# A change to a kernel

A Trainium2 kernel in Tile. Each change is traced through the code before it is run; then its result is given, and at the end why.

## The inputs

From the reference program:

~~~python
kernel_name = 'mk_xattn_seq_d1_seqx_r4_c0c116'
~~~

The reference program's inputs, by name, type and shape:

~~~text
x: float32 [64, 256, 320]
ctx_2048: float32 [64, 77, 512]
fside_Bx4x4_0: float32 [64, 4, 4]
L0_xattn_w_q: float32 [320, 320]
L0_xattn_w_k: float32 [512, 320]
L0_xattn_w_v: float32 [512, 320]
L0_xattn_w_k_ip: float32 [512, 320]
L0_xattn_w_v_ip: float32 [512, 320]
L0_xattn_w_out: float32 [320, 320]
L0_xattn_b_out: float32 [320]
~~~

## The kernel

This version passes the check below.

~~~python
from contextlib import ExitStack
import numpy as np
import concourse.bass as bass
import concourse.tile as tile
from concourse import mybir
from concourse._compat import with_exitstack
F32 = mybir.dt.float32
F16 = mybir.dt.float16
AF = mybir.ActivationFunctionType
ALU = mybir.AluOpType
AX = mybir.AxisListType
PSUM = bass.MemoryType.PSUM
DRAM = bass.MemoryType.DRAM
B, S, D, C = 64, 256, 320, 512
TXT, IPN, H, DH = 69, 8, 20, 16
KEYS = TXT + IPN
NB = 4
NCH = B // NB
NCH_RUN = NCH
TOK = NB * S
NQT = TOK // 128
NTR = 7
GH = [6, 6, 8]
GR = [96, 96, 128]
G0 = [0, 6, 12]
PADR = 32
NEG_RAW = 40000.0
SW = 64.0
SV = 256.0
def _consts():
    m = np.zeros((128, 32), np.float32)
    r = np.arange(128)
    a = ((r < 32) | ((r >= 64) & (r < 80))) & (r < 96)
    m[:, 0] = a
    m[:, 1] = (~a) & (r < 96)
    m[:, 2] = r >= 59
    m[:, 3] = (r >= 51) & (r < 59)
    m[:, 4] = (r >= 32) & (r < 40)
    m[:, 5] = (r >= 11) & (r < 48)
    m[:, 6] = r < 32
    for j in range(8):
        m[:, 8 + j] = r // 16 == j
    m[0, 16] = 1.0
    m[1, 17] = 1.0
    kc = np.zeros((9, 3, 128), np.float16)
    kc[0, 0, 59:128] = -1
    kc[1, 0, 51:59] = -1
    kc[2, 0, 0:32] = -1
    kc[3, 0, 32:40] = -1
    kc[0, 1, 11:48] = -1
    kc[2, 1, 59:128] = -1
    kc[3, 1, 51:59] = -1
    kc[2, 2, 11:48] = -1
    ind = np.zeros((5, 8), np.float16)
    ind[0, 0:4] = 1
    for j in range(4):
        ind[1 + j, 4 + j] = 1
    kc[4:, 0, 51:59] = ind
    kc[4:, 0, 32:40] = ind
    kc[4:, 1, 51:59] = ind
    ipind = np.tile(ind, (1, H))
    ones = np.zeros((128, 7), np.float16)
    ones[51:59, 0] = 1
    ones[59:128, 1] = 1
    ones[32:40, 2] = 1
    ones[0:32, 3] = 1
    ones[11:48, 4] = 1
    ones[51:59, 5] = 1
    ones[59:128, 6] = 1
    return m, kc, ipind, ones, np.eye(128, dtype=np.float16)
@with_exitstack
def body(ctx, tc, xT, xn, cT, cI, wq, wk, wv, wki, wvi, wo, bo, bb, gx, gy, cm, kc, ipind, onc, idn, out):
    nc = tc.nc
    V, A, P, T, SY = nc.vector, nc.scalar, nc.gpsimd, nc.tensor, nc.sync
    cp = ctx.enter_context(tc.tile_pool(name="cp", bufs=1))
    dr = ctx.enter_context(tc.tile_pool(name="dr", bufs=2, space=DRAM))
    dr1 = ctx.enter_context(tc.tile_pool(name="dr1", bufs=1, space=DRAM))
    ps_m = ctx.enter_context(tc.tile_pool(name="ps_m", bufs=2, space=PSUM))
    ps_1 = ctx.enter_context(tc.tile_pool(name="ps_1", bufs=2, space=PSUM))
    ps_2 = ctx.enter_context(tc.tile_pool(name="ps_2", bufs=2, space=PSUM))
    ps_a = ctx.enter_context(tc.tile_pool(name="ps_a", bufs=2, space=PSUM))
    def mm(name):
        return ps_m.tile([128, 512], F32, tag="mm", name=name)
    def split(dst_h, dst_l, src, scale):
        A.activation(dst_h, src, AF.Copy, scale=scale)
        V.scalar_tensor_tensor(dst_l, src, scale, dst_h, ALU.mult, ALU.subtract)
    CM = cp.tile([128, 32], F32, name="CM")
    SY.dma_start(CM, cm)
    IDN = cp.tile([128, 128], F16, name="IDN")
    SY.dma_start(IDN, idn)
    IPI = cp.tile([5, 160], F16, name="IPI")
    SY.dma_start(IPI, ipind)
    ONC = cp.tile([128, 7], F16, name="ONC")
    SY.dma_start(ONC, onc)
    ONE2 = cp.tile([2, 128], F16, name="ONE2")
    V.memset(ONE2, 1.0)
    mA, mB, mT0, m51, m32, mT1, _ = (CM[:, j : j + 1] for j in range(7))
    WQH = cp.tile([128, 3, 320], F16, name="WQH")
    WQL = cp.tile([128, 3, 320], F16, name="WQL")
    WKH = cp.tile([128, 4, 320], F16, name="WKH")
    WKL = cp.tile([128, 4, 320], F16, name="WKL")
    WVH = cp.tile([128, 4, 336], F16, name="WVH")
    WVL = cp.tile([128, 4, 336], F16, name="WVL")
    WOH = cp.tile([128, 5, 320], F16, name="WOH")
    WOL = cp.tile([128, 3, 320], F16, name="WOL")
    pw = tc.tile_pool(name="pw", bufs=2)
    pwl = pw.__enter__()
    def load_w(src, h, l, scale):
        n = h.shape[1] * h.shape[2]
        f = pwl.tile([128, 1600], F32, tag="wload", name=f"wl{nc.next_id()}")
        f = f[:, :n].rearrange("p (k n) -> p k n", n=h.shape[2])
        SY.dma_start(f, src)
        A.activation(h, f, AF.Copy, scale=scale)
        k = l.shape[1]
        V.scalar_tensor_tensor(l, f[:, :k], scale, h[:, :k], ALU.mult, ALU.subtract)
    load_w(wq, WQH, WQL, SW)
    load_w(wk, WKH, WKL, SW)
    load_w(wv, WVH, WVL, SV)
    load_w(wo, WOH, WOL, SV)
    BF = cp.tile([2, 320], F32, name="BF")
    SY.dma_start(BF, bo)
    BH = cp.tile([2, 320], F16, name="BH")
    BL = cp.tile([2, 320], F16, name="BL")
    BS = cp.tile([2, 320], F16, name="BS")
    split(BH, BL, BF, SV)
    V.tensor_scalar(BH, BH, CM[0:2, 16:17], None, ALU.mult)
    V.scalar_tensor_tensor(BS, BL, CM[0:2, 17:18], BH, ALU.mult, ALU.add)
    MKD = dr1.tile([5, B, S], F16, name="MKD")
    bbt = cp.tile([B, 16], F32, name="bbt")
    SY.dma_start(bbt, bb)
    with tc.tile_pool(name="pmask", bufs=1) as pm:
        gxt = pm.tile([B, S], F32, name="gxt")
        SY.dma_start(gxt, gx)
        gyt = pm.tile([B, S], F32, name="gyt")
        SY.dma_start(gyt, gy)
        ins = pm.tile([B, 4, S], F32, name="ins")
        t1 = pm.tile([B, S], F32, name="t1")
        mk = pm.tile([B, 5, S], F16, name="mk")
        for j in range(4):
            V.tensor_scalar(t1, gxt, bbt[:, 4 * j : 4 * j + 1], None, ALU.is_ge)
            V.scalar_tensor_tensor(t1, gxt, bbt[:, 4 * j + 2 : 4 * j + 3], t1, ALU.is_le, ALU.mult)
            V.scalar_tensor_tensor(t1, gyt, bbt[:, 4 * j + 1 : 4 * j + 2], t1, ALU.is_ge, ALU.mult)
            V.scalar_tensor_tensor(ins[:, j], gyt, bbt[:, 4 * j + 3 : 4 * j + 4], t1, ALU.is_le, ALU.mult)
            V.tensor_scalar(mk[:, 1 + j], ins[:, j], 1.0, NEG_RAW, ALU.subtract, ALU.mult)
        V.tensor_tensor(t1, ins[:, 0], ins[:, 1], ALU.max)
        V.tensor_tensor(t1, ins[:, 2], t1, ALU.max)
        V.tensor_tensor(t1, ins[:, 3], t1, ALU.max)
        V.tensor_scalar(mk[:, 0], t1, -NEG_RAW, None, ALU.mult)
        SY.dma_start(MKD.rearrange("r b s -> b r s"), mk)
    KI = cp.tile([128, 3, 2, B * IPN], F16, name="KI")
    VID = dr1.tile([B * IPN, 3, 2, 112], F16, name="VID")
    with tc.tile_pool(name="pip", bufs=1) as pi:
        WIH = pi.tile([128, 4, 336], F16, name="WIH")
        WIL = pi.tile([128, 4, 336], F16, name="WIL")
        cif = pi.tile([128, 4, 512], F32, name="cif")
        SY.dma_start(cif, cI)
        cih = pi.tile([128, 4, 512], F16, name="cih")
        cil = pi.tile([128, 4, 512], F16, name="cil")
        split(cih, cil, cif, 1.0)
        load_w(wki, WIH[:, :, :320], WIL[:, :, :320], SW)
        for g in range(3):
            ps = mm(f"pki{g}")
            cs = slice(96 * g, 96 * g + GR[g])
            o = ps[: GR[g], :512]
            n = 0
            for k in range(4):
                for w, c_ in ((WIH, cih), (WIH, cil), (WIL, cih)):
                    T.matmul(o, w[:, k, cs], c_[:, k, :], start=(n == 0), stop=(n == 11))
                    n += 1
            split(KI[: GR[g], g, 0], KI[: GR[g], g, 1], o, 1.0 / SW)
        load_w(wvi, WIH, WIL, SV)
        for u in range(4):
            ps = mm(f"pvi{u}")
            o = ps[:, :336]
            n = 0
            for k in range(4):
                for w, c_ in ((WIH, cih), (WIL, cih), (WIH, cil)):
                    T.matmul(o, c_[:, k, 128 * u : 128 * u + 128], w[:, k, :], start=(n == 0), stop=(n == 11))
                    n += 1
            vt = pi.tile([128, 3, 2, 112], F16, tag="vit", name=f"vit{u}")
            o3 = o.rearrange("p (t n) -> p t n", t=3)
            split(vt[:, :, 0], vt[:, :, 1], o3, 1.0 / SV)
            SY.dma_start(VID[128 * u : 128 * u + 128], vt)
    pw.__exit__(None, None, None)
    p1 = ctx.enter_context(tc.tile_pool(name="p1", bufs=1))
    p2 = ctx.enter_context(tc.tile_pool(name="p2", bufs=2))
    p3 = ctx.enter_context(tc.tile_pool(name="p3", bufs=3))
    pp = ctx.enter_context(tc.tile_pool(name="pp", bufs=6))
    NR = 3
    KS, VE, QP = [], [], []
    for i in range(NR + 1):
        k = cp.tile([128, NB, 2, 128], F16, name=f"KS{i}")
        P.memset(k, 0.0)
        last = i == NR
        for b in range(NB):
            SY.dma_start(k[96:105, b, 0], kc[:, 0])
            SY.dma_start(k[96:105, b, 1], kc[:, 2 if last else 1])
        KS.append(k)
        v = cp.tile([128, NB, 2, 7, 17], F16, name=f"VE{i}")
        P.memset(v, 0.0)
        for b in range(NB):
            V.tensor_copy(v[:, b, 0, :, 16], ONC)
        VE.append(v)
    for i in range(NR):
        QP.append(cp.tile([128, 2, TOK], F16, name=f"QP{i}"))
    VI2 = [cp.tile([128, 2, NB, 2, 112], F16, name=f"VI{i}") for i in range(2)]
    for i in range(2):
        P.memset(VI2[i][32:64], 0.0)
    VSD = dr1.tile([PADR + B * TXT, 3, 2, 112], F16, name="VSD")
    with tc.tile_pool(name="pz", bufs=1) as pz:
        z = pz.tile([PADR, 672], F16, name="z")
        V.memset(z, 0.0)
        SY.dma_start(VSD[0:PADR].rearrange("r t h n -> r (t h n)"), z)
    qp_chunk = [-1] * NR
    class Chunk:
        pass
    def prep(c):
        st = Chunk()
        st.c = c
        st.steps = []
        steps = st.steps
        def s_load():
            st.msk = p2.tile([5, TOK], F16, tag="msk", name=f"msk{c}")
            SY.dma_start(st.msk, MKD[:, NB * c : NB * c + NB, :].rearrange("r b s -> r (b s)"))
            cf = p1.tile([128, 4, NB * TXT], F32, tag="cf", name=f"cf{c}")
            SY.dma_start(cf, cT[c])
            st.ch = p1.tile([128, 4, NB * TXT], F16, tag="ch", name=f"ch{c}")
            st.cl = p1.tile([128, 4, NB * TXT], F16, tag="cl", name=f"cl{c}")
            split(st.ch, st.cl, cf, 1.0)
        steps.append(s_load)
        st.QHL = [
            p2.tile([GR[g], 2, TOK], F16, tag=f"qhl{g}", name=f"qhl{c}_{g}") for g in range(3)
        ]
        def s_x(hf):
            xf = p1.tile([128, 3, 512], F32, tag="xf", name=f"xf{c}_{hf}")
            SY.dma_start(xf, xT[2 * c + hf])
            st.xh = p2.tile([128, 3, 512], F16, tag="xh", name=f"xh{c}_{hf}")
            st.xl = p2.tile([128, 2, 512], F16, tag="xl", name=f"xl{c}_{hf}")
            A.activation(st.xh, xf, AF.Copy)
            P.tensor_tensor(st.xl, xf[:, 0:2], st.xh[:, 0:2], ALU.subtract)
            P.tensor_tensor(st.xh[64:128, 2], xf[64:128, 2], st.xh[64:128, 2], ALU.subtract)
        def s_q(hf, g):
            ps = mm(f"pq{c}_{hf}_{g}")
            o = ps[: GR[g], :512]
            cs = slice(96 * g, 96 * g + GR[g])
            T.matmul(o, WQH[:, 0, cs], st.xh[:, 0], start=True, stop=False)
            T.matmul(o, WQL[:, 0, cs], st.xh[:, 0], start=False, stop=False)
            T.matmul(o, WQH[:, 1, cs], st.xh[:, 1], start=False, stop=False)
            T.matmul(o, WQL[:, 1, cs], st.xh[:, 1], start=False, stop=False)
            T.matmul(o, WQH[:, 0, cs], st.xl[:, 0], start=False, stop=False)
            T.matmul(o, WQH[:, 1, cs], st.xl[:, 1], start=False, stop=False)
            T.matmul(o, WQH[:, 2, cs], st.xh[:, 2], start=False, stop=False)
            T.matmul(o, WQL[0:64, 2, cs], st.xh[0:64, 2], start=False, stop=True)
            ts = slice(512 * hf, 512 * hf + 512)
            split(st.QHL[g][:, 0, ts], st.QHL[g][:, 1, ts], o, 1.0 / SW)
        def s_k(g):
            ps = mm(f"pk{c}_{g}")
            o = ps[: GR[g], : NB * TXT]
            cs = slice(96 * g, 96 * g + GR[g])
            n = 0
            for k in range(4):
                for w, c_ in ((WKH, st.ch), (WKL, st.ch), (WKH, st.cl)):
                    T.matmul(o, w[:, k, cs], c_[:, k, :], start=(n == 0), stop=(n == 11))
                    n += 1
            kh = p1.tile([GR[g], 2, NB, 85], F16, tag=f"khl{g}", name=f"khl{c}_{g}")
            o3 = o.rearrange("p (b k) -> p b k", b=NB)
            split(kh[:, 0, :, 8:77], kh[:, 1, :, 8:77], o3, 1.0 / SW)
            kin = KI[: GR[g], g, :, 32 * c : 32 * c + 32].rearrange("p l (b j) -> p l b j", b=NB)
            P.tensor_copy(kh[:, :, :, 0:8], kin)
            P.tensor_copy(kh[:, :, :, 77:85], kin)
            if g == 0:
                st.ksd = dr.tile([D, 2, NB * 85], F16, tag="ksd", name=f"ksd{c}")
                st.KB = [None] * 3
            SY.dma_start(st.ksd[96 * g : 96 * g + GR[g]], kh.rearrange("p l b k -> p l (b k)"))
            kb = p1.tile([GR[g], NB, GH[g], KEYS], F16, tag=f"kb{g}", name=f"kb{c}_{g}")
            for j in range(GH[g]):
                P.tensor_scalar(kb[:, :, j, :], kh[:, 0, :, 0:77], CM[: GR[g], 8 + j : 9 + j], None, ALU.mult)
            st.KB[g] = kb
        def s_kd():
            st.KD = p1.tile([96, 13, NB * 85], F16, tag="kd", name=f"kd{c}")
            s = st.ksd
            for d0, n, r0 in ((0, 7, 0), (7, 6, 16)):
                for l, rows in ((0, slice(0, 64, 2)), (0, slice(1, 64, 2)), (1, slice(64, 96))):
                    src = bass.AP(tensor=s.tensor, offset=s[r0:, l, 0:].offset, ap=[[2 * NB * 85, 32], [48 * 2 * NB * 85, n], [1, NB * 85]])
                    SY.dma_start(st.KD[rows, d0 : d0 + n], src)
        def s_v(u):
            ps = mm(f"pv{c}_{u}")
            o = ps[:92, :336]
            us = slice(92 * u, 92 * u + 92)
            n = 0
            for k in range(4):
                for w, c_ in ((WVH, st.ch), (WVL, st.ch), (WVH, st.cl)):
                    T.matmul(o, c_[:, k, us], w[:, k, :], start=(n == 0), stop=(n == 11))
                    n += 1
            vt = p2.tile([92, 3, 2, 112], F16, tag="vt", name=f"vt{c}_{u}")
            o3 = o.rearrange("p (t n) -> p t n", t=3)
            split(vt[:, :, 0], vt[:, :, 1], o3, 1.0 / SV)
            r0 = PADR + NB * TXT * c + 92 * u
            SY.dma_start(VSD[r0 : r0 + 92], vt)
        def s_va():
            st.VA = p1.tile([128, NB, 2, 112], F16, tag="va", name=f"va{c}")
            st.VB = p1.tile([128, NB, 2, 112], F16, tag="vb", name=f"vb{c}")
            VI = VI2[c % 2]
            R = 672
            def src(typ, key0, rows):
                off = VSD[PADR + NB * TXT * c + key0 :, typ : typ + 1, 0:, 0:].offset
                return bass.AP(tensor=VSD.tensor, offset=off, ap=[[R, rows], [TXT * R, NB], [1, 224]])
            def dst(t, r0, r1):
                return t[r0:r1].rearrange("p b l n -> p b (l n)")
            SY.dma_start(dst(st.VA, 0, 32), src(1, 37, 32))
            SY.dma_start(dst(st.VA, 32, 128), src(0, -27, 96))
            SY.dma_start(dst(st.VB, 0, 48), src(1, -11, 48))
            SY.dma_start(dst(st.VB, 48, 128), src(2, -11, 80))
            def isrc(typ):
                off = VID[NB * IPN * c :, typ : typ + 1, 0:, 0:].offset
                return bass.AP(tensor=VID.tensor, offset=off, ap=[[R, 8], [IPN * R, NB], [1, 224]])
            SY.dma_start(dst(VI[:, 0], 32, 40), isrc(1))
            SY.dma_start(dst(VI[:, 0], 51, 59), isrc(0))
            SY.dma_start(dst(VI[:, 1], 51, 59), isrc(2))
        def s_max(q):
            b = q // 2
            qs = slice(128 * q, 128 * q + 128)
            if q == 0:
                st.m16 = p2.tile([128, NQT, H, 2], F16, tag="m16", name=f"m16_{c}")
                st.mT = p2.tile([40, TOK], F16, tag="mT", name=f"mT{c}")
            l = [st.QHL[g][:, 0, qs] for g in range(3)]
            def r(g, j0, j1, k0, k1):
                return st.KB[g][:, b, j0:j1, k0:k1]
            def view(ps, h0, nh, nk):
                return ps[:, h0 * nk : (h0 + nh) * nk].rearrange("p (h k) -> p h k", k=nk)
            for i, (h0, parts) in enumerate(((0, ((0, 0, 6),)), (6, ((1, 0, 6), (2, 0, 1))), (13, ((2, 1, 8),)))):
                ps = ps_1.tile([128, 512], F32, tag="s1", name=f"s1_{c}_{q}_{i}")
                w = 0
                for g, j0, j1 in parts:
                    T.matmul(view(ps, w, j1 - j0, TXT), l[g], r(g, j0, j1, 8, 77), start=True, stop=True)
                    w += j1 - j0
                V.tensor_reduce(st.m16[:, q, h0 : h0 + w, 0], view(ps, 0, w, TXT), AX.X, ALU.max)
            ps = ps_1.tile([128, 512], F32, tag="s1", name=f"s1_{c}_{q}_i")
            for g in range(3):
                T.matmul(view(ps, G0[g], GH[g], IPN), l[g], r(g, 0, GH[g], 0, 8), start=(g == 0), stop=False, skip_group_check=True)
            T.matmul(ps[:, :160], st.msk[:, qs], IPI, start=False, stop=True, skip_group_check=True)
            V.tensor_reduce(st.m16[:, q, :, 1], view(ps, 0, H, IPN), AX.X, ALU.max)
            if q % 4 == 3:
                pt = ps_m.tile([128, 1024], F16, tag="mm", name=f"mt{c}_{q}")
                for k in range(4):
                    T.transpose(pt[:40, 128 * k : 128 * k + 128], st.m16[:, q - 3 + k].rearrange("p h t -> p (h t)"), IDN)
                A.copy(st.mT[:, 128 * (q - 3) : 128 * (q + 1)], pt[:40, :512])
        for hf in range(2):
            steps.append(lambda hf=hf: s_x(hf))
            for g in range(3):
                steps.append(lambda hf=hf, g=g: s_q(hf, g))
        for g in range(3):
            steps.append(lambda g=g: s_k(g))
        steps.append(s_kd)
        for u in range(3):
            steps.append(lambda u=u: s_v(u))
        steps.append(s_va)
        for q in range(NQT):
            steps.append(lambda q=q: s_max(q))
        return st
    ring = [0]
    def attn(st, i, fill):
        c = st.c
        last = i == NTR - 1
        r = ring[0] % NR
        ring[0] += 1
        qp = QP[r]
        ks = KS[NR if last else r]
        ve = VE[NR if last else r]
        if qp_chunk[r] != c:
            qp_chunk[r] = c
            for t in range(2):
                SY.dma_start(qp[100:105, t], st.msk)
        for t in range(1 if last else 2):
            h = 3 * i + t
            g = 2 if h >= 12 else h // 6
            r0 = 16 * (h - G0[g])
            SY.dma_start(qp[0:64, t], st.QHL[g][r0 : r0 + 32])
            SY.dma_start(qp[64:96, t], st.QHL[g][r0 : r0 + 32, 0])
            SY.dma_start(qp[96:100, t], st.mT[2 * h : 2 * h + 4])
        def kd(j):
            return st.KD[:, j].rearrange("p (b k) -> p b k", b=NB)
        P.tensor_scalar(ks[0:96, :, 0, 0:40], kd(i)[:, :, 45:85], mB[0:96], None, ALU.mult)
        P.tensor_scalar(ks[0:96, :, 0, 51:128], kd(i)[:, :, 0:77], mA[0:96], None, ALU.mult)
        if last:
            P.tensor_scalar(ks[0:96, :, 1, 11:48], kd(i)[:, :, 8:45], mB[0:96], None, ALU.mult)
        else:
            P.tensor_scalar(ks[0:96, :, 1, 11:48], kd(7 + i)[:, :, 8:45], mA[0:96], None, ALU.mult)
            P.tensor_scalar(ks[0:96, :, 1, 51:128], kd(7 + i)[:, :, 0:77], mB[0:96], None, ALU.mult)
        def vcol(t, p0, p1_):
            return t[p0:p1_, :, :, 16 * i : 16 * i + 16].rearrange("p b l n -> p (b l) n")
        def vdst(blk, p0, p1_):
            return ve[p0:p1_, :, :, blk, 0:16].rearrange("p b l n -> p (b l) n")
        P.tensor_scalar(vdst(0, 32, 64), vcol(VI2[c % 2][:, 0], 32, 64), m51[32:64], None, ALU.mult)
        P.tensor_scalar(vdst(1, 0, 128), vcol(st.VA, 0, 128), mT0, None, ALU.mult)
        P.tensor_scalar(vdst(2, 32, 64), vcol(VI2[c % 2][:, 0], 32, 64), m32[32:64], None, ALU.mult)
        P.tensor_copy(vdst(3, 0, 32), vcol(st.VA, 0, 32))
        P.tensor_scalar(vdst(4, 0, 64), vcol(st.VB, 0, 64), mT1[0:64], None, ALU.mult)
        if not last:
            P.tensor_scalar(vdst(5, 32, 64), vcol(VI2[c % 2][:, 1], 32, 64), m51[32:64], None, ALU.mult)
            P.tensor_scalar(vdst(6, 0, 128), vcol(st.VB, 0, 128), mT0, None, ALU.mult)
        nblk = 4 if last else 6
        for hf in range(2):
            pa = ps_a.tile([128, 4, 128], F32, tag="av", name=f"av{c}_{i}_{hf}")
            for bb_ in range(2):
                b = 2 * hf + bb_
                p2_ = ps_2.tile([128, 2, 256], F32, tag="s2", name=f"s2_{c}_{i}_{b}")
                cols = slice(256 * b, 256 * b + 256)
                T.matmul(p2_[:, 0], ks[0:105, b, 0], qp[0:105, 0, cols], start=True, stop=True)
                T.matmul(p2_[:, 1], ks[0:105, b, 1], qp[0:105, 0 if last else 1, cols], start=True, stop=True)
                ph = pp.tile([128, 2, 256], F16, tag="ph", name=f"ph{c}_{i}_{b}")
                pl = pp.tile([128, 2, 256], F16, tag="pl", name=f"pl{c}_{i}_{b}")
                pe = p3.tile([128, 2, 256], F32, tag="pe", name=f"pe{c}_{i}_{b}")
                A.activation(ph, p2_, AF.Exp, scale=0.25)
                A.activation(pe, p2_, AF.Exp, scale=0.25)
                V.tensor_tensor(pl, pe, ph, ALU.subtract)
                for k in range(2):
                    q = 2 * bb_ + k
                    kc_ = slice(128 * k, 128 * k + 128)
                    bsl = slice(4, 5) if last else slice(4, 7)
                    nB = 17 * (bsl.stop - bsl.start)
                    oA, oB = pa[:, q, 0:68], pa[:, q, 51 : 51 + nB]
                    first = q == 0
                    n = 0
                    for pt_, l in ((ph, 0), (ph, 1), (pl, 0)):
                        T.matmul(oA, pt_[:, 0, kc_], ve[:, b, l, 0:4].rearrange("p k n -> p (k n)"), start=(first and n == 0), stop=(n == 2), skip_group_check=True)
                        T.matmul(oB, pt_[:, 1, kc_], ve[:, b, l, bsl].rearrange("p k n -> p (k n)"), start=False, stop=(n == 2), skip_group_check=True)
                        n += 1
            pv = pa[:, :, 0 : 17 * nblk].rearrange("p q (k n) -> p q k n", n=17)
            rc = p2.tile([128, 4, 6], F32, tag="rc", name=f"rc{c}_{i}_{hf}")
            V.reciprocal(rc[:, :, :nblk], pv[:, :, :, 16])
            a2 = p2.tile([128, 4, 6, 16], F32, tag="a2", name=f"a2_{c}_{i}_{hf}")
            V.tensor_tensor(a2[:, :, :nblk], pv[:, :, :, 0:16], rc[:, :, :nblk].unsqueeze(3).to_broadcast([128, 4, nblk, 16]), ALU.mult)
            a3 = a2[:, :, :nblk].rearrange("p q (h t) n -> p q h t n", t=2)
            nh = nblk // 2
            dst = st.AS[hf][:, :, 48 * i : 48 * i + 16 * nh].rearrange("p q (h n) -> p q h n", n=16)
            P.tensor_tensor(dst, a3[:, :, :, 0], a3[:, :, :, 1], ALU.add)
            fill()
    def outp(st, hf):
        c = st.c
        b0 = NB * c + 2 * hf
        xr = p1.tile([128, 4, D], F32, tag="xr", name=f"xr{c}_{hf}")
        SY.dma_start(xr, xn[b0 : b0 + 2].rearrange("b (q p) d -> p (b q) d", p=128))
        for q in range(4):
            if q % 2 == 0:
                as_ = st.AS[hf][:, q : q + 2]
                ahl = p2.tile([128, 2, 640], F16, tag="ahl", name=f"ahl{c}_{hf}_{q}")
                A.copy(ahl[:, :, 0:320], as_)
                P.tensor_tensor(ahl[:, :, 320:640], as_, ahl[:, :, 0:320], ALU.subtract)
                ob = p2.tile([128, 2, D], F32, tag="ob", name=f"ob{c}_{hf}_{q}")
            pt = ps_m.tile([128, 1024], F16, tag="mm", name=f"at{c}_{hf}_{q}")
            for k in range(5):
                T.transpose(pt[:, 128 * k : 128 * k + 128], ahl[:, q % 2, 128 * k : 128 * k + 128], IDN)
            at = p2.tile([128, 5, 128], F16, tag="at", name=f"ats{c}_{hf}_{q}")
            A.copy(at.rearrange("p k n -> p (k n)"), pt[:, :640])
            po = mm(f"po{c}_{hf}_{q}")
            o = po[:, :D]
            T.matmul(o, ONE2, BS, start=True, stop=False)
            T.matmul(o, at[0:64, 2], WOL[0:64, 2], start=False, stop=False)
            for k in range(2):
                T.matmul(o, at[:, k], WOL[:, k], start=False, stop=False)
            for k in range(5):
                T.matmul(o, at[:, k], WOH[:, k], start=False, stop=(k == 4))
            V.scalar_tensor_tensor(ob[:, q % 2], o, 1.0 / SV, xr[:, q], ALU.mult, ALU.add)
            if q % 2 == 1:
                SY.dma_start(out[b0 + q // 2].rearrange("(q p) d -> p q d", p=128), ob)
    nxt = prep(0)
    for s in nxt.steps:
        s()
    prev = None
    for c in range(NCH_RUN):
        st = nxt
        st.AS = [p3.tile([128, 4, D], F32, tag="as", name=f"as{c}_{hf}") for hf in range(2)]
        nxt = prep(c + 1) if c + 1 < NCH_RUN else None
        todo = list(nxt.steps) if nxt else []
        if prev is not None:
            todo = [lambda p=prev: outp(p, 0), lambda p=prev: outp(p, 1)] + todo
        tot = len(todo)
        done = [0, 0]
        def fill():
            done[1] += 1
            want = -(-tot * done[1] // (2 * NTR))
            while done[0] < min(want, tot):
                todo[done[0]]()
                done[0] += 1
        for i in range(NTR):
            attn(st, i, fill)
        prev = st
    outp(prev, 0)
    outp(prev, 1)
_NAMES = ["xT", "xn", "cT", "cI", "wq", "wk", "wv", "wki", "wvi", "wo", "bo", "bb", "gx", "gy", "cm", "kc", "ipind", "onc", "idn"]
def _layout(x, ctx_2048, fside_Bx4x4_0, L0_xattn_w_q, L0_xattn_w_k, L0_xattn_w_v, L0_xattn_w_k_ip, L0_xattn_w_v_ip, L0_xattn_w_out, L0_xattn_b_out):
    import jax.numpy as jnp
    f = lambda a: np.ascontiguousarray(np.asarray(a, dtype=np.float32))
    x, ctx = f(x), f(ctx_2048)
    xt = x.reshape(B * S, D).T
    xt = np.concatenate([xt[0:256], xt[256:320], xt[256:320]], 0)
    xT = xt.reshape(3, 128, 2 * NCH, 512).transpose(2, 1, 0, 3)
    ct = ctx[:, :TXT].reshape(B * TXT, C).T
    cT = ct.reshape(4, 128, NCH, NB * TXT).transpose(2, 1, 0, 3)
    ci = ctx[:, TXT:].reshape(B * IPN, C).T
    cI = ci.reshape(4, 128, B * IPN).transpose(1, 0, 2)
    def w4(w):
        return w.reshape(4, 128, w.shape[1]).transpose(1, 0, 2)
    order = np.concatenate([np.arange(16 * h, 16 * h + 16) for t in range(3) for h in range(t, H, 3)])
    def wv_(w):
        return w4(np.concatenate([f(w)[:, order], np.zeros((C, 16), np.float32)], 1))
    w = f(L0_xattn_w_q)
    wq = np.concatenate([w[0:256], w[256:320], w[256:320]], 0).reshape(3, 128, D).transpose(1, 0, 2)
    w = f(L0_xattn_w_out)
    wo = np.concatenate([w, w], 0).reshape(5, 128, D).transpose(1, 0, 2)
    bo = np.stack([f(L0_xattn_b_out)] * 2)
    lin = np.asarray(jnp.linspace(0.0, 1.0, 16, dtype=jnp.float32))
    gx = np.tile(lin, 16)
    gy = np.repeat(lin, 16)
    cm, kc, ipind, onc, idn = _consts()
    arrs = [
        xT, x, cT, cI, wq, w4(f(L0_xattn_w_k)), wv_(L0_xattn_w_v), w4(f(L0_xattn_w_k_ip)), wv_(L0_xattn_w_v_ip), wo, bo,
        f(fside_Bx4x4_0).reshape(B, 16), np.tile(gx, (B, 1)), np.tile(gy, (B, 1)), cm, kc, ipind, onc, idn,
    ]
    return {n: np.ascontiguousarray(a) for n, a in zip(_NAMES, arrs)}
def build(arrays):
    import concourse.bacc as bacc
    nc = bacc.Bacc("TRN2", target_bir_lowering=False, num_devices=1)
    args = [nc.dram_tensor(n, a.shape, mybir.dt.from_np(a.dtype), kind="ExternalInput").ap() for n, a in arrays.items()]
    o = nc.dram_tensor("out", (B, S, D), F32, kind="ExternalOutput").ap()
    with tile.TileContext(nc) as tc:
        body(tc, *args, o)
    return nc
def kernel(**inputs):
    from concourse.bass_utils import run_bass_kernel_spmd
    arrays = _layout(**inputs)
    nc = build(arrays)
    r = run_bass_kernel_spmd(nc, [arrays], core_ids=[0])
    return r.results[0]["out"]
~~~

## The check

Each version is built for the chip and then run in the instruction-level simulator with its race detector on. The run must end, and the outputs must be finite and agree with the reference within bounds. A version can fail by a data race, a semaphore race, a deadlock, NaN or inf, wrong values, a read of memory that it has not written, or a refusal by the build. The simulator fills memory that was never written with NaN and refuses most reads of bytes that still belong to an earlier tile. Tile gives a tile its slot at its first write; tiles of one tag take their slots in the order in which the code first writes them, while other ready work may be reordered; a deadlock over slots is found when the kernel is built. The race detector takes semaphore waits and drains, with what follows from them, as order. Queue order serves between TensorE's matmuls and transposes, except in the row-tile case below; on another engine it does not order a compute instruction's write after an earlier compute instruction's read, whatever the distance. It also counts as data races, when nothing orders them, two engines on one PSUM bank and 32-partition quadrant, reads included; two matmuls from different row tiles of one tiling mode into one bank and quadrant; and two Pool instructions in which different Q7 cores both read or both write the same 16 partitions, the cores being counted from each operand's start partition. A wait on an engine's compute instruction covers its earlier compute instructions. Most reads of SBUF or PSUM bytes last written under another tensor's name are refused, padding included.

## Change 1, to the kernel above

~~~diff
--- before.py
+++ after.py
@@ -92,6 +92,8 @@
     SY.dma_start(IPI, ipind)
     ONC = cp.tile([128, 7], F16, name="ONC")
     SY.dma_start(ONC, onc)
+    HM = cp.tile([128, 8, KEYS], F16, name="HM")
+    V.tensor_copy(HM, CM[:, 8:16].unsqueeze(2).to_broadcast([128, 8, KEYS]))
     ONE2 = cp.tile([2, 128], F16, name="ONE2")
     V.memset(ONE2, 1.0)
     mA, mB, mT0, m51, m32, mT1, _ = (CM[:, j : j + 1] for j in range(7))
@@ -196,10 +198,11 @@
             SY.dma_start(k[96:105, b, 0], kc[:, 0])
             SY.dma_start(k[96:105, b, 1], kc[:, 2 if last else 1])
         KS.append(k)
-        v = cp.tile([128, NB, 2, 7, 17], F16, name=f"VE{i}")
+    for i in range(2):
+        v = cp.tile([128, NB, 2, NTR, 7, 17], F16, name=f"VE{i}")
         P.memset(v, 0.0)
         for b in range(NB):
-            V.tensor_copy(v[:, b, 0, :, 16], ONC)
+            V.tensor_copy(v[:, b, 0, :, :, 16], ONC.unsqueeze(1).to_broadcast([128, NTR, 7]))
         VE.append(v)
     for i in range(NR):
         QP.append(cp.tile([128, 2, TOK], F16, name=f"QP{i}"))
@@ -273,8 +276,13 @@
                 st.KB = [None] * 3
             SY.dma_start(st.ksd[96 * g : 96 * g + GR[g]], kh.rearrange("p l b k -> p l (b k)"))
             kb = p1.tile([GR[g], NB, GH[g], KEYS], F16, tag=f"kb{g}", name=f"kb{c}_{g}")
-            for j in range(GH[g]):
-                P.tensor_scalar(kb[:, :, j, :], kh[:, 0, :, 0:77], CM[: GR[g], 8 + j : 9 + j], None, ALU.mult)
+            n = GH[g]
+            V.tensor_tensor(
+                kb,
+                kh[:, 0, :, 0:KEYS].unsqueeze(2).to_broadcast([GR[g], NB, n, KEYS]),
+                HM[: GR[g], :n].unsqueeze(1).to_broadcast([GR[g], NB, n, KEYS]),
+                ALU.mult,
+            )
             st.KB[g] = kb
         def s_kd():
             st.KD = p1.tile([96, 13, NB * 85], F16, tag="kd", name=f"kd{c}")
@@ -317,6 +325,23 @@
             SY.dma_start(dst(VI[:, 0], 32, 40), isrc(1))
             SY.dma_start(dst(VI[:, 0], 51, 59), isrc(0))
             SY.dma_start(dst(VI[:, 1], 51, 59), isrc(2))
+        def s_ve():
+            ve = VE[c % 2]
+            def go(blk, src, p0, p1_, n, m):
+                o = ve[p0:p1_, :, :, 0:n, blk, 0:16].rearrange("p b l i n -> p (b l) i n")
+                s = src[p0:p1_, :, :, 0 : 16 * n].rearrange("p b l (i n) -> p (b l) i n", n=16)
+                if m is None:
+                    V.tensor_copy(o, s)
+                else:
+                    V.tensor_scalar(o, s, m[p0:p1_], None, ALU.mult)
+            vi = VI2[c % 2]
+            go(0, vi[:, 0], 32, 64, 7, m51)
+            go(1, st.VA, 0, 128, 7, mT0)
+            go(2, vi[:, 0], 32, 64, 7, m32)
+            go(3, st.VA, 0, 32, 7, None)
+            go(4, st.VB, 0, 64, 7, mT1)
+            go(5, vi[:, 1], 32, 64, 6, m51)
+            go(6, st.VB, 0, 128, 6, mT0)
         def s_max(q):
             b = q // 2
             qs = slice(128 * q, 128 * q + 128)
@@ -355,6 +380,7 @@
         for u in range(3):
             steps.append(lambda u=u: s_v(u))
         steps.append(s_va)
+        steps.append(s_ve)
         for q in range(NQT):
             steps.append(lambda q=q: s_max(q))
         return st
@@ -366,7 +392,7 @@
         ring[0] += 1
         qp = QP[r]
         ks = KS[NR if last else r]
-        ve = VE[NR if last else r]
+        ve = VE[c % 2][:, :, :, i]
         if qp_chunk[r] != c:
             qp_chunk[r] = c
             for t in range(2):
@@ -380,25 +406,13 @@
             SY.dma_start(qp[96:100, t], st.mT[2 * h : 2 * h + 4])
         def kd(j):
             return st.KD[:, j].rearrange("p (b k) -> p b k", b=NB)
-        P.tensor_scalar(ks[0:96, :, 0, 0:40], kd(i)[:, :, 45:85], mB[0:96], None, ALU.mult)
-        P.tensor_scalar(ks[0:96, :, 0, 51:128], kd(i)[:, :, 0:77], mA[0:96], None, ALU.mult)
+        V.tensor_scalar(ks[0:96, :, 0, 0:40], kd(i)[:, :, 45:85], mB[0:96], None, ALU.mult)
+        V.tensor_scalar(ks[0:96, :, 0, 51:128], kd(i)[:, :, 0:77], mA[0:96], None, ALU.mult)
         if last:
-            P.tensor_scalar(ks[0:96, :, 1, 11:48], kd(i)[:, :, 8:45], mB[0:96], None, ALU.mult)
+            V.tensor_scalar(ks[0:96, :, 1, 11:48], kd(i)[:, :, 8:45], mB[0:96], None, ALU.mult)
         else:
-            P.tensor_scalar(ks[0:96, :, 1, 11:48], kd(7 + i)[:, :, 8:45], mA[0:96], None, ALU.mult)
-            P.tensor_scalar(ks[0:96, :, 1, 51:128], kd(7 + i)[:, :, 0:77], mB[0:96], None, ALU.mult)
-        def vcol(t, p0, p1_):
-            return t[p0:p1_, :, :, 16 * i : 16 * i + 16].rearrange("p b l n -> p (b l) n")
-        def vdst(blk, p0, p1_):
-            return ve[p0:p1_, :, :, blk, 0:16].rearrange("p b l n -> p (b l) n")
-        P.tensor_scalar(vdst(0, 32, 64), vcol(VI2[c % 2][:, 0], 32, 64), m51[32:64], None, ALU.mult)
-        P.tensor_scalar(vdst(1, 0, 128), vcol(st.VA, 0, 128), mT0, None, ALU.mult)
-        P.tensor_scalar(vdst(2, 32, 64), vcol(VI2[c % 2][:, 0], 32, 64), m32[32:64], None, ALU.mult)
-        P.tensor_copy(vdst(3, 0, 32), vcol(st.VA, 0, 32))
-        P.tensor_scalar(vdst(4, 0, 64), vcol(st.VB, 0, 64), mT1[0:64], None, ALU.mult)
-        if not last:
-            P.tensor_scalar(vdst(5, 32, 64), vcol(VI2[c % 2][:, 1], 32, 64), m51[32:64], None, ALU.mult)
-            P.tensor_scalar(vdst(6, 0, 128), vcol(st.VB, 0, 128), mT0, None, ALU.mult)
+            V.tensor_scalar(ks[0:96, :, 1, 11:48], kd(7 + i)[:, :, 8:45], mA[0:96], None, ALU.mult)
+            V.tensor_scalar(ks[0:96, :, 1, 51:128], kd(7 + i)[:, :, 0:77], mB[0:96], None, ALU.mult)
         nblk = 4 if last else 6
         for hf in range(2):
             pa = ps_a.tile([128, 4, 128], F32, tag="av", name=f"av{c}_{i}_{hf}")
@@ -413,7 +427,7 @@
                 pe = p3.tile([128, 2, 256], F32, tag="pe", name=f"pe{c}_{i}_{b}")
                 A.activation(ph, p2_, AF.Exp, scale=0.25)
                 A.activation(pe, p2_, AF.Exp, scale=0.25)
-                V.tensor_tensor(pl, pe, ph, ALU.subtract)
+                (P if b % 2 == 1 and i < 6 else V).tensor_tensor(pl, pe, ph, ALU.subtract)
                 for k in range(2):
                     q = 2 * bb_ + k
                     kc_ = slice(128 * k, 128 * k + 128)
~~~

### Trace

1. Hunks, in order.
 - Setup: new cp tile `HM` [128, 8, 77] F16, written by VectorE from `CM[:, 8:16]`.
 - `VE`: four tiles [128, 4, 2, 7, 17] become two tiles [128, 4, 2, 7, 7, 17]. The ones column is broadcast over `NTR`.
 - `s_k`: the Pool loop over `j` becomes one VectorE `tensor_tensor` into `kb`.
 - New step `s_ve`: seven VectorE writes into `VE[c % 2]`, from `VI2`, `st.VA` and `st.VB`. It is appended after `s_va`.
 - `attn`: `ve` becomes a view `VE[c % 2][:, :, :, i]`. The `ks` writes move from Pool to VectorE, and the per-`i` `ve` writes go.
 - `pl`: the subtract runs on Pool for odd `b` with `i < 6`.
 - No PSUM tile, DRAM tile or hand-written semaphore changes.

2. `HM` operands. The source `CM[:, 8:16].unsqueeze(2).to_broadcast([128, 8, KEYS])` reads F32 columns loaded by `SY.dma_start(CM, cm)`. Column `8 + j` is 1 where `r // 16 == j`, so `HM[r, j, :]` is the head mask. Tile orders the copy after the DMA. All 8 × 77 elements are written before `s_k` reads them, which closes the unwritten-read question.

3. `kb` arithmetic. For g = 2, `GR[g]` = 128 and n = 8, so out, in0 and in1 are all [128, 4, 8, 77]. Both inputs start at partition 0, so no quadrant mismatch arises. For g = 0 and 1 the shape is [96, 4, 6, 77]. The values equal those of the removed loop, since the mask is 0 or 1. This closes.

4. `VE` initialisation. Does each `i` get its ones? `v[:, b, 0, :, :, 16]` is [128, 7, 7], and `ONC.unsqueeze(1)` repeats the seven block columns over `i`. Each `VE` tile is zeroed first by `P.memset(v, 0.0)`. The order between the two is a tracked write after write. Every element is defined; closed.

5. `s_ve` indices. Block 0 has n = 7: `src[32:64, :, :, 0:112]` splits into (i 7, n 16) and the output is `ve[32:64, :, :, 0:7, 0, 0:16]`. With b and l merged, both are [32, 8, 7, 16]. At i = 6 the columns are 96 to 111, as in the old `16 * i : 16 * i + 16`. Blocks 5 and 6 use n = 6, so i = 6 keeps zeros there, and the last trip reads only `slice(4, 5)` of B. The scalar `m[p0:p1_]` starts in the same quadrant as its source (32 with 32, 0 with 0). Values hold.

6. Reuse of `VE[c % 2]`. `s_ve` for chunk c + 1 runs from `fill` during chunk c's attention and writes the other tile. Chunk c + 2 writes the first tile again, during chunk c + 1, after chunk c's matmuls in program order. The tracked write-after-read dependency gives the waits. Closed.

7. The `pl` subtract on Pool. `pe`, `ph` and `pl` all lie in SBUF, so no PSUM operand reaches Pool. All start at partition 0, so each Q7 core reads and writes its own 16 partitions. Likewise `ks[0:96, ...]` on VectorE reads `st.KD` from partition 0. Both are legal.

8. Space: does the larger `VE` fit? One new tile takes 4·2·7·7·17·2 = 13328 bytes per partition, padded to 13344, and two take 26688. The old four took 4 × 1920 = 7680. `HM` adds 1248. Growth is 20256 bytes, so the full total is needed.

9. Pool cp after the change, bytes per partition.
 - CM 128, IDN 256, IPI 320, ONC 32, HM 1248, ONE2 256: 2240.
 - WQ 3840, WK 5120, WV 5376, WO 3200 + 1920: 19456.
 - BF 1280, BH, BL and BS 1920, bbt 64: 3264.
 - KI 6144, KS 4 × 2048 = 8192, VE 26688, QP 3 × 4096 = 12288, VI2 2 × 3584 = 7168: 60480.
 - Sum: 85440.

10. Pool p1, one buffer: cf 4416, ch and cl 4416, xf 6144, khl 3 × 1376 = 4128 after padding, kb 3712 + 3712 + 4928 = 12352, kd 8864, va and vb 3584, xr 5120. Sum: 49024.

11. Pool p2, two buffers: msk 2048, qhl 12288, xh 3072, xl 2048, vt 1344, m16 640, mT 2048, rc 96, a2 1536, ahl 2560, ob 2560, at 1280. These make 31520, times 2 is 63040. Pool p3, three buffers: pe 2048 + as 5120, 21504 in all. Pool pp, six buffers: ph 1024 + pl 1024, 12288 in all.

12. Total: 85440 + 49024 + 63040 + 21504 + 12288 = 231296 bytes. The Trainium skill's SBUF page gives 224 KiB per partition active on trn2, with about 208 KiB usable after the descriptor scratch: 229376 and 212992 bytes. The passing version by the same sum is 231296 − 20256 = 211040, which is about 1,800 under about 212,800, so the sum agrees with a kernel that builds. The new total is about 18,500 above the usable limit and 1920 above the whole active memory.

13. Could anything overlap to save space? `pw`, `pmask`, `pip` and `pz` are closed and are not in the sum. cp, p1, p2, p3 and pp are entered on `ctx` and live to the end of `body`. The diff shrinks no tag and lowers no `bufs`; `kb` and `KS` keep their sizes. Nothing gives back 18 KB.

14. Weighing. The dataflow changes of steps 2 to 7 hold under tracing. The `VE` growth is independent of any schedule and is met while slots are placed, before any instruction is simulated. The forecast is that the build refuses the kernel for lack of SBUF space.

Verdict before the run: the build refuses it (chance of passing: 4 in 100).

### Result

The version was refused by the build.

~~~text
ValueError: Not enough space for pool "p3" with 21 kb per partition, max_allocated=0 in MemoryType.SB. There was 14.96875 kb per partition left
  Pool allocated at kernel.py:189
  line 547, in kernel: nc = build(arrays)
  line 542, in build: body(tc, *args, o)
~~~

## Trying a fix

Steps 8 to 13 found this. The message shows p3 (21504 bytes) finding 15328 left; pp and pz then need 12288 and 1344, leaving 19808 bytes missing. Keeping both `VE` tiles requires recovering that from slots: one-use staging tiles, `VI2`, and pp.

~~~diff
--- before.py
+++ after.py
@@ -188,5 +188,5 @@
     p2 = ctx.enter_context(tc.tile_pool(name="p2", bufs=2))
     p3 = ctx.enter_context(tc.tile_pool(name="p3", bufs=3))
-    pp = ctx.enter_context(tc.tile_pool(name="pp", bufs=6))
+    pp = ctx.enter_context(tc.tile_pool(name="pp", bufs=2))
     NR = 3
     KS, VE, QP = [], [], []
@@ -207,7 +207,6 @@
     for i in range(NR):
         QP.append(cp.tile([128, 2, TOK], F16, name=f"QP{i}"))
-    VI2 = [cp.tile([128, 2, NB, 2, 112], F16, name=f"VI{i}") for i in range(2)]
-    for i in range(2):
-        P.memset(VI2[i][32:64], 0.0)
+    VI1 = cp.tile([128, 2, NB, 2, 112], F16, name="VI1")
+    P.memset(VI1[32:64], 0.0)
     VSD = dr1.tile([PADR + B * TXT, 3, 2, 112], F16, name="VSD")
     with tc.tile_pool(name="pz", bufs=1) as pz:
@@ -226,5 +225,5 @@
             st.msk = p2.tile([5, TOK], F16, tag="msk", name=f"msk{c}")
             SY.dma_start(st.msk, MKD[:, NB * c : NB * c + NB, :].rearrange("r b s -> r (b s)"))
-            cf = p1.tile([128, 4, NB * TXT], F32, tag="cf", name=f"cf{c}")
+            cf = p1.tile([128, 4, NB * TXT], F32, tag="xf", name=f"cf{c}")
             SY.dma_start(cf, cT[c])
             st.ch = p1.tile([128, 4, NB * TXT], F16, tag="ch", name=f"ch{c}")
@@ -309,5 +308,5 @@
             st.VA = p1.tile([128, NB, 2, 112], F16, tag="va", name=f"va{c}")
             st.VB = p1.tile([128, NB, 2, 112], F16, tag="vb", name=f"vb{c}")
-            VI = VI2[c % 2]
+            VI = VI1
             R = 672
             def src(typ, key0, rows):
@@ -335,5 +334,5 @@
                 else:
                     V.tensor_scalar(o, s, m[p0:p1_], None, ALU.mult)
-            vi = VI2[c % 2]
+            vi = VI1
             go(0, vi[:, 0], 32, 64, 7, m51)
             go(1, st.VA, 0, 128, 7, mT0)
@@ -454,5 +453,5 @@
         c = st.c
         b0 = NB * c + 2 * hf
-        xr = p1.tile([128, 4, D], F32, tag="xr", name=f"xr{c}_{hf}")
+        xr = p1.tile([128, 4, D], F32, tag="xf", name=f"xr{c}_{hf}")
         SY.dma_start(xr, xn[b0 : b0 + 2].rearrange("b (q p) d -> p (b q) d", p=128))
         for q in range(4):
~~~

Sharing tag `xf` recovers 4416 + 5120 bytes, one `VI1` 3584 and pp 8192: 21312 against 19808, so 1504 remain. Each shared tile ends its use before the next tile's first write in code order, so no slot cycle is expected. `VI1` is read only in `s_ve`, before the next `s_va`. The remaining risk is a race hidden so far, chiefly from the `pl` subtract on Pool beside instructions starting at partition 64. Chance of passing: 77 in 100.

The patched version passed the check.

The run confirms that the patched version fits and that no second fault shows in the check, the race feared for the `pl` subtract included; it was not run on a chip. The patch cures the fault and keeps the whole change. It gives up buffering: four slots of each pp tag, the second `VI2` tile, and separate staging for `cf`, `xf` and `xr`. No hunk was tested alone. `z` could also move into `pwl` before that pool closes.

## Why change 1 failed

The rule comes from the message: each pool must fit in the SBUF left per partition beside the pools still live. Before the change these lines were protected by a thin margin: the passing kernel totals 211040 bytes, or 212384 with pz, under the usable limit of about 212,800. `VE` carried no `NTR` axis there, so the first six trips of a chunk shared a ring of three small tiles, and the last trip used a fourth.

On a chip. The build refuses this version, so no program exists and nothing reaches a chip.

The trace in hindsight. Steps 8 to 12 hold, and so does the finding of step 13 that nothing gives back 18 KB. By step 12's 212992, p3 would have found 15488 bytes left. The message gives 160 fewer, and these go unexplained. The trace did not name the pool at which the build stops; the message settles that as p3. Step 13 is wrong to leave pz out of the sum as closed: it opens while p1, p2, p3 and pp are entered. The data flow of steps 2 to 7 was first run in the patched version, which passed; no second fault showed.

To carry over. When a change enlarges or adds a tile, or raises `bufs`, add up every live pool in padded bytes against the usable SBUF of about 208 KiB, including any short-lived pool opened beside them.
